# A change to a kernel

A Trainium2 kernel in raw Bass. Each change is traced through the code before it is run; then its result is given, and at the end why.

## The inputs

From the reference program:

~~~python
kernel_name = 'mk_early_fusion_d1_tok_img768_r4_b605f3'
~~~

The reference program's inputs, by name, type and shape:

~~~text
x: float32 [32, 3, 96, 96]
txt: float32 [32, 128, 192]
L0_tok_ln_gamma: float32 [3840]
L0_tok_ln_beta: float32 [3840]
L0_tok_W: float32 [192, 3840]
L0_tok_b: float32 [192]
L0_attn_w_key: float32 [512, 192]
L0_attn_w_value: float32 [512, 192]
L0_attn_w_query: float32 [512, 192]
L0_attn_w_gate: float32 [8, 192]
L0_attn_w_out: float32 [192, 512]
L0_ffn_norm_w: float32 [192]
L0_ffn_router_w: float32 [8, 192]
L0_ffn_gate_w: float32 [8, 384, 192]
L0_ffn_up_w: float32 [8, 384, 192]
L0_ffn_down_w: float32 [8, 192, 384]
~~~

## The kernel

This version passes the check below. Parts that the changes do not touch are left out, as marked.

~~~python
import itertools
from contextlib import ExitStack
import concourse.bass as bass
from concourse import mybir
ALU = mybir.AluOpType
ACT = mybir.ActivationFunctionType
AX = mybir.AxisListType
F32 = mybir.dt.float32
F32R = mybir.dt.float32r
BF16 = mybir.dt.bfloat16
I32 = mybir.dt.int32
U32 = mybir.dt.uint32
P = 128
B = 32
D = 192
DH = 96
GRID = 6
NPATCH = GRID * GRID
CH = 3
PARTS = 5
PFEAT = 16 * 16 * PARTS * CH
SEQ = 164
TQ = 4
TILES = SEQ // TQ
PTILES = NPATCH // TQ
CHUNK = 16
TEXT0 = 2 * CHUNK
HEAD_S = 3 * CHUNK
CT_TILES = CHUNK // TQ
CHUNKS = -(-SEQ // CHUNK)
NH = 8
DK = 64
SPAD = CHUNKS * CHUNK
NE = 8
DE = 384
FC = DE // P
REGION = TILES * P + P
SLOTS = TILES * 2 + NE - 1
TAB = SLOTS + 2
D1 = P
D2 = D - P
LN_EPS = 1e-5
RMS_EPS = 1e-6
DECAY = 0.95
WRITE = 0.1
C_KEY, C_TOK = 0, CHUNKS
# ... lines 47 to 49 left out
C_SLOT = C_EXP + NE
C_DEST = C_SLOT + TAB
C_PAD = C_DEST + TILES
C_EPS = C_PAD + 2
C_SEL = C_EPS + 2
C_PICK = C_SEL + TQ
C_ONE = C_PICK + CHUNK
C_ALL = C_ONE + 2
WCOLS = 30
# ... lines 59 to 67 stand in the diff
UNITS = DOWN_UNITS + 3 * NE
# ... lines 69 to 75 stand in the diff
    def __init__(self, eng, sem):
        self.eng, self.sem, self.base, self.n = eng, sem, 0, 0
    def mark(self, ins):
        self.n += 1
        return ins.then_inc(self.sem, 1)
    def wait(self):
        self.eng.wait_ge(self.sem, self.base + self.n)
    def wait_apart(self):
        self.wait()
        self.eng.nop(nofuse=True)
    def link(self, ins):
        self.mark(ins)
        self.wait()
def build(nc, pixels, bands, text, W, bias, attn_w, par, norm_w, router_w, gu_w, down_w, consts, out):
    with ExitStack() as ctx:
# ... lines 91 to 100 left out
        def sb(name, shape, dt=F32):
            n = 4 if dt != BF16 else 2
            for s in shape[1:]:
                n *= s
            return at(name, shape, dt, room(n))
        def sem(name):
            return ctx.enter_context(nc.semaphore(name))
# ... lines 108 to 115 left out
        wkT = aw[0:DH, 0:1024].rearrange("p (m f) -> p m f", m=2)
        wvT = aw[0:DH, 1024:2048].rearrange("p (m f) -> p m f", m=2)
# ... lines 118 to 121 left out
        x0T = at("x0T", [DH, 2, SPAD], F32, r_gh + 15872)
        sqjunk = at("sqjunk", [P, CH, 16, 32], BF16, r_gh + 17280 + 1536)
        k0T, v0T = (at(n, [P, 4, SPAD], F32, r_gh + 17280 + 2816 * i) for i, n in enumerate(("k0T", "v0T")))
        r_wd = r_w + NE * 3 * 2 * DE * 4
        wa = at("wa", [P, NE * 3 * 2 * DE], F32R, r_w)
        wa5 = wa[:].rearrange("p (e r w f) -> p e r w f", e=NE, r=3, w=2)
        wd = at("wd", [P, NE * FC * 2 * D], F32R, r_wd)
        wd4 = wd[:].rearrange("p (g h d) -> p g h d", h=2, d=D)
        ring = [at(f"ring{i}", [P, DE], F32, r_gh + 18688 + 1536 * i) for i in range(RING)]
# ... lines 131 to 135 left out
        keysT = at("keysT", [DH, 2, CHUNKS, P], F32, r_kv)
        valsT = at("valsT", [DH, 2, CHUNKS, P], F32, r_kv + 2 * CHUNKS * P * 4)
# ... lines 138 to 159 left out
        wts = sb("wts", [P, TILES * 2])
        esum = sb("esum", [P, TILES])
# ... lines 162 to 164 left out
        cst = sb("cst", [P, C_ALL])
        ident = sb("ident", [P, P])
# ... lines 167 to 170 left out
        onesf = sb("onesf", [P, P])
        qpar = sb("qpar", [P, Q_ALL])
# ... lines 173 to 179 stand in the diff
        gpick = sb("gpick", [P, CHUNKS, CHUNK])
        gsum = sb("gsum", [P, CHUNKS])
        kgate = sb("kgate", [P, CHUNKS])
        sc = sb("sc", [P, 3, 12])
# ... lines 184 to 186 left out
        stats = sb("stats", [P, 9, 6])
        mvt = sb("mvt", [P, TILES, 2])
        lt = sb("lt", [P, 6, TILES])
        std1, rstd1, den1, a1, b1, aD = (lt[:, k, :] for k in range(6))
# ... lines 191 to 193 left out
        rs = sb("rs", [P, CHUNKS, 2, 4])
# ... lines 195 to 198 left out
        top8 = sb("top8", [P, CHUNKS * 4 * 8])
# ... lines 200 to 215 left out
        ydram = nc.dram_tensor("ydram", [2 * TOKENS + 4 * P, D], F32, kind="Internal").ap()
        bank = [ctx.enter_context(nc.psum_tensor(f"bank{i}", [P, 512], F32)) for i in range(5)]
        pair = ctx.enter_context(nc.psum_tensor("pair", [P, 1024], F32))
# ... lines 219 to 227 left out
        s_rawd, s_rawm = sem("raw_down_in"), [sem(f"raw_main_in{e}") for e in range(NE)]
        s_rawr = [sem(f"raw_rest_in{i}") for i in range(RING)]
# ... lines 230 to 235 left out
        s_sq = sem("squares")
        s_pat, s_patout, s_pv, s_psd = sem("patch_mm"), sem("patch_read"), sem("patch_var"), sem("patch_std")
        s_ptok = sem("patch_tokens")
        s_v0, s_sd0, s_x0n, s_x0t, s_x0T = (sem(n) for n in ("var0", "std0", "x0_norm", "x0T_mm", "x0T_out"))
        s_wqc, s_rw8, s_h1, s_zpad = sem("queries_centred"), sem("router_in"), sem("text_normed"), sem("pads_zeroed")
        s_rsel, s_pick, s_head = sem("selection_ready"), sem("selection_mm"), sem("selection_out")
        s_k0, s_k0out, s_k0head, s_v0head = (sem(n) for n in ("projection_mm", "projection_out", "key_head_out", "value_head_out"))
        s_kv, s_kvout, s_vvout, s_g8, s_g8out, s_gs, s_kgr = (sem(n) for n in (
            "kv_mm", "keys_out", "vals_out", "gate_mm", "gate_out", "gate_picked", "gate_ready"))
        s_v1, s_sd1, s_r1 = sem("var1"), sem("std1"), sem("rstd1")
        s_t, s_xT = sem("xT_mm"), sem("xT_out")
# ... lines 247 to 253 left out
        s_hi, s_lo, s_cnt = sem("expert_high"), sem("expert_low"), sem("counts_ready")
# ... lines 255 to 259 left out
        s_ht, s_hth, s_htl, s_dn, s_y = (sem(n) for n in (
            "hiddenT_mm", "hiddenT_high", "hiddenT_low", "down_mm", "y_ready"))
# ... lines 262 to 269 stand in the diff
        def seat(h):
            return NH // 2 * (h % 2) + h // 2
        def wcol(dr):
            return 6 * (dr + 1) + (0, 0, 3, 6)[dr + 1]
        def pipeline(eng, step, parts, ahead, peel=0):
# ... lines 275 to 281 left out
            with eng.Fori(0, n) as i:
                for b in range(2):
# ... lines 284 to 289 stand in the diff
            return 32 * (c // XBUF)
        def unit(n):
# ... lines 292 to 309 stand in the diff
                sp.dma_start(wraw[:, 15 * i:15 * i + 15, :], W[:, 15 * i:15 * i + 15, :]).then_inc(s_wraw[i], 16)
            for i in range(2):
                sp.dma_start(imgT[:, 2 * i:2 * i + 2], pixels[:, 2 * i:2 * i + 2]).then_inc(s_img[i], 16)
            for i in range(2):
                sp.dma_start(band[i][:], bands[:, i]).then_inc(s_band[i], 16)
            sp.dma_start(imgT[:, 4:6], pixels[:, 4:6]).then_inc(s_img[2], 16)
            sp.dma_start(hres3[:, PTILES:TILES, :], text).then_inc(s_txt, 16)
            sp.wait_ge(s_wprep, 1)
            sp.wait_ge(s_row, 1)
            for q in range(TQ):
                sp.dma_start(x0[32 * q:32 * q + 32, :], text[32 * q]).then_inc(s_x0, 16)
            sp.dma_start(imgT[:, 6:8], pixels[:, 6:8]).then_inc(s_img[3], 16)
            sp.dma_start(aw[:], attn_w).then_inc(s_attw, 16)
# ... lines 323 to 331 stand in the diff
            for r in range(2 * NE):
                if r >= RING:
                    sp.wait_ge(s_lo, DOWN_UNITS + 3 * ((r - RING) // 2) + (r - RING) % 2 + 2)
                for half in range(2):
                    sp.dma_start(ring[r % RING][64 * half:64 * half + 64, :], gu_w[P:D, r // 2, r % 2]).then_inc(s_rawr[r % RING], 16)
            sp.dma_start(disp[NE * REGION:NE * REGION + P, :], zrow[:]).then_inc(s_zf, 16)
# ... lines 338 to 347 left out
            def load_slot(s, b, first=False):
# ... lines 349 to 351 left out
                row = sp.value_load(tab[0:1, 0, bass.ds(s, 1)], min_val=0, max_val=NE * REGION)
# ... lines 353 to 356 left out
            with sp.Fori(0, SLOTS // 2 - 1) as i:
                for b in range(2):
                    load_slot(2 * i + 2 + b, b)
            if SLOTS % 2:
# ... lines 361 to 367 stand in the diff
                sp.wait_ge(s_out[side], 16 * 2 * -(-TILES // GROUP))
        @block.scalar
        def _(act):
            steps = Steps(act, s_act)
            act.dma_start(qpar[:], par).then_inc(s_par, 16)
            act.dma_start(cst[:], consts).then_inc(s_cst, 16)
# ... lines 374 to 388 left out
                square(sqjunk[:, :, 0:8, 0:16], band[i % 2][:, :, 8:16, 16 * j + 8:16 * j + 24], 12 * j + 3 * i + 2)
                square(sqjunk[:, :, 0:8, 0:16], band[(i + 1) % 2][:, :, 0:8, 16 * j + 8:16 * j + 24], 12 * j + 3 * i + 3)
            def projection(n):
                act.wait_ge(s_k0, n + 1)
                to = (k0T, v0T)[n // 2]
                nc.scalar.copy(to[:, 2 * (n % 2):2 * (n % 2) + 2, TEXT0:SPAD],
                               bank[PROJ_BANK[n]][:, 0:2 * (SPAD - TEXT0)].rearrange("p (k s) -> p k s", k=2)).then_inc(s_k0out, 1)
# ... lines 396 to 408 stand in the diff
                act.wait_ge(s_pv, p + 1)
                nc.scalar.activation(sd2[:, p:p + 1], sd2[:, 16 + p:17 + p], ACT.Sqrt).then_inc(s_psd, 1)
# ... lines 411 to 414 left out
                if 0 < p < 5:
                    add_norm(p - 1)
                if p == 4:
# ... lines 418 to 439 stand in the diff
                    act.wait_ge(s_nu, c - 1)
# ... lines 441 to 451 stand in the diff
                if c >= 2:
                    act.wait_ge(s_nu, c - 1)
                nc.scalar.activation(crow[c % 2][:], bank[7][:, D:D + XC], ACT.Copy,
                                     scale=kgate[:, c:c + 1]).then_inc(s_rows, 1)
                nc.scalar.copy(arow[c % 2][:], bank[7][:, 0:D]).then_inc(s_rows, 1)
# ... lines 457 to 460 left out
            def std2(c):
# ... lines 462 to 464 left out
                nc.scalar.activation(sq[:, 1, 0:nt(c)], v, ACT.Sqrt, scale=1.0 + RMS_EPS,
                                     bias=cst[:, C_EPS + 1:C_EPS + 2]).then_inc(s_sd2, 1)
            def norm2(c):
# ... lines 468 to 475 left out
                for j in range(n):
                    nc.scalar.activation(xfd[c % XBUF][:, j, 0:D], hres3[:, 4 * c + j, :], ACT.Identity,
                                         scale=rs[:, c, 1, j:j + 1], bias=bb[:, c, 1, j:j + 1]).then_inc(s_xf, 1)
            def add_norm2(c):
                for j in range(nt(c)):
# ... lines 481 to 502 stand in the diff
            for c in range(CHUNKS):
                if c + 1 < CHUNKS:
                    xT_out(c + 1, 0)
# ... lines 506 to 519 left out
                std2(c)
                if c == 0:
# ... lines 522 to 527 stand in the diff
                    nc.scalar.copy(xh[b][:], bank[5][:, 0:2 * P]).then_inc(s_xh, 1)
                if "s" in parts:
# ... lines 530 to 534 left out
                if "t" in parts:
# ... lines 536 to 538 left out
                        act.wait_ge(s_y, k - 2)
                    nc.scalar.copy(ylo[o][:], bank[6 + o][:, D:2 * D]).then_inc(s_ylo, 1)
# ... lines 541 to 550 stand in the diff
            pool.memset(onesf[:], 1.0).then_inc(s_pool, 1)
            pool.memset(ident[:], 0.0).then_inc(s_pool, 1)
# ... lines 553 to 583 left out
        def _(pe):
# ... lines 585 to 615 left out
            def project(dst, w, hp, a, b):
                for m in range(2):
                    ins = pe.matmul(dst, w[:, m, P * hp:P * hp + P], x0T[:, m, a:b], start=(m == 0), stop=(m == 1))
                return ins
            def values_of(h, m, which):
                o = 64 * (h % 2)
                return ((wq, k0T), (woT, v0T))[which][0][o:o + 64, h // 2, DH * m:DH * m + DH]
            def text_kv(which, hp):
                w = SPAD - TEXT0
                if hp >= 2:
                    pe.wait_ge((s_kvout, s_vvout)[which], 2 * hp - 2)
                elif which:
                    pe.wait_ge(s_kvout, 2 * hp + 6)
                for m in range(2):
                    for o in range(2):
                        ins = pe.matmul(bank[4 + 2 * (hp % 2) + o][0:DH, w * m:w * m + w], values_of(2 * hp + o, m, which),
                                        (k0T, v0T)[which][64 * o:64 * o + 64, hp, TEXT0:SPAD], start=True, stop=True)
                        if m:
                            ins.then_inc(s_kv, 1)
            def head_kv(which, hp):
                for m in range(2):
                    for o in range(2):
                        ins = pe.matmul(bank[4 + 2 * which + o][0:DH, 192 * m:192 * m + 192].rearrange(
                                            "p (c f) -> p c f", c=3)[:, :, CHUNK * hp:CHUNK * hp + CHUNK],
                                        values_of(2 * hp + o, m, which), (k0T, v0T)[which][64 * o:64 * o + 64, hp, 0:HEAD_S],
# ... lines 641 to 646 stand in the diff
            for m in range(2):
                ins = pe.transpose(bank[2][0:DH, P * m:P * m + P], x0n[:, DH * m:DH * m + DH], ident[:])
            ins.then_inc(s_x0t, 1)
            patch(7)
            pe.wait_ge(s_attw, 16)
            pe.wait_ge(s_x0T, 1)
            for n in range(4):
                w = SPAD - TEXT0
                for k in range(2):
                    ins = project(bank[PROJ_BANK[n]][:, w * k:w * k + w], (wkT, wvT)[n // 2], 2 * (n % 2) + k, TEXT0, SPAD)
                ins.then_inc(s_k0, 1)
            patch(8)
            pe.wait_ge(s_patout, 8)
            pe.wait_ge(s_k0out, 4)
# ... lines 661 to 701 stand in the diff
                for k in range(4):
                    pe.transpose(bank[7][:, DH * k:DH * k + DH], (keysT, valsT)[k // 2][:, k % 2, c, :], ident[0:DH, 0:DH])
# ... lines 704 to 722 left out
            def ranks(c):
# ... lines 724 to 726 left out
                pe.matmul(o, onesb[:], ecs[:, :, 0:nt(c)], start=False, stop=True).then_inc(s_pf, 1)
            def state(c):
                pe.wait_ge(s_ns, c + 1)
                for m in range(2):
# ... lines 731 to 737 stand in the diff
            rows(0)
# ... lines 739 to 832 left out
        def _(v):
# ... lines 834 to 863 left out
            v.tensor_scalar(rw8[:], rw8[:], rwm[:], None, ALU.subtract).then_inc(s_router, 1)
            st.mark(v.memset(eb[:], 0.0))
            st.link(v.memset(smask[:], 1.0))
            st.mark(v.memset(smask[:, :, 0:1], 0.0))
# ... lines 868 to 873 stand in the diff
            v.memset(x0T[:], 0.0).then_inc(s_zpad, 1)
            st.wait()
# ... lines 876 to 881 left out
            st.link(v.tensor_copy(zrow[:, D + 1:DROW], cst[:, C_PAD:C_PAD + 2]))
            mean, var, q = (sd2[:, 25 + k:26 + k] for k in range(3))
# ... lines 884 to 895 stand in the diff
                                       op0=ALU.mult, op1=ALU.add).then_inc(s_patout, 1)
            def patch_norm(p):
                i, j = p // 3, p % 3
                t, inv = tmp[p % 2], sd2[:, 28 + p % 2:29 + p % 2]
                v.wait_ge(s_patout, p + 1)
                v.wait_ge(s_psd, p + 1)
                st.link(v.reciprocal(inv, sd2[:, p:p + 1]))
                for q4 in range(4):
                    tt = GRID * (3 * (q4 // 2) + i) + 3 * (q4 % 2) + j
                    a, o = 32 * q4, 32 * (tt % TQ)
                    ins = v.scalar_tensor_tensor(out=hres3[o:o + 32, tt // TQ, :], in0=t[a:a + 32, :],
                                                 scalar=inv[a:a + 32, :], in1=constb[a:a + 32, :],
                                                 op0=ALU.mult, op1=ALU.add)
                ins.then_inc(s_ptok, 1)
            def bn1(tiles, at):
                for t in tiles:
                    st.mark(v.bn_stats(stats[:, t - at, :], hres3[:, t, :]))
                st.wait_apart()
                for t in tiles:
# ... lines 915 to 938 stand in the diff
                if 0 < p < 5:
                    scale1(p - 1)
                if p == 4:
# ... lines 942 to 948 left out
                    v.tensor_tensor(wq, wq, wqm[:].unsqueeze(2).to_broadcast([P, 4, D]), ALU.subtract).then_inc(s_wqc, 1)
                if p == 5:
                    v.wait_ge(s_sd0, 1)
                    st.link(v.reciprocal(sx[:, 2:3], sx[:, 0:1]))
                    v.wait_ge(s_v0, 1)
# ... lines 954 to 981 stand in the diff
                                    cst[:, C_PICK:C_PICK + CHUNK].unsqueeze(1).to_broadcast([P, CHUNKS, CHUNK]), ALU.mult))
# ... lines 983 to 990 stand in the diff
                v.wait_ge(s_kv, 3 * NH + NH + g - 1)
                v.tensor_copy(valsT[:, :, 0:3, 64 * g:64 * g + 64],
                              bank[6 + g][0:DH, 0:384].rearrange("p (m c s) -> p m c s", m=2, c=3)).then_inc(s_vvout, 1)
            v.wait_ge(s_kvout, NH + 2)
            v.memset(bank[4][0:DH, 0:2 * XC], 0.0).then_inc(s_st0, 1)
            st.wait()
# ... lines 997 to 1049 left out
            def places(c):
# ... lines 1051 to 1062 left out
                v.scalar_tensor_tensor(out=posu[x][:, 0:2 * n], in0=fi, scalar=float(REGION), in1=rk,
                                       op0=ALU.mult, op1=ALU.add).then_inc(s_pos, 1)
            def scale2(c):
                n = nt(c)
                v.wait_ge(s_sd2, c + 1)
                st.link(v.reciprocal(rs[:, c, :, 0:n], sq[:, :, 0:n]))
                st.mark(v.tensor_scalar(a2[:, c, 0:n], rs[:, c, 0, 0:n], 1.0, None, ALU.add))
# ... lines 1070 to 1091 stand in the diff
                    low(n)
                residual(c)
# ... lines 1094 to 1122 left out
            st.link(v.tensor_tensor(slotf[:, 1, :], slotf[:, 1, :], slotf[:, 2, :], ALU.add))
            st.link(v.tensor_scalar(slotf[:, 1, :], slotf[:, 1, :], float(P), float(NE * REGION), ALU.mult, ALU.min))
            st.link(v.tensor_scalar(slotf[:, 0, :], slotf[:, 0, :], float(NE - 1), None, ALU.min))
# ... lines 1126 to 1131 stand in the diff
                    v.scalar_tensor_tensor(out=dest[:, bass.ds(k + 2, 1)], in0=xs[b][:, 2 * P:2 * P + 1],
                                           scalar=slotf[:, 0, bass.ds(k + 2, 1)],
                                           in1=xs[b][:, 2 * P + 1 + b:2 * P + 2 + b],
                                           op0=ALU.not_equal, op1=ALU.add).then_inc(s_dest, 1)
                    v.wait_ge(s_xh, k + 3)
                    v.tensor_tensor(xl[b][:], bank[5][:, 0:2 * P], xh[b][:].bitcast(F32), ALU.subtract).then_inc(s_xlo, 1)
# ... lines 1138 to 1141 left out
                if "h" in parts:
                    v.wait_ge(s_hth, k + 1)
                    v.tensor_tensor(htl[b][:], bank[4][:, 0:DE], hth[b][:].bitcast(F32), ALU.subtract).then_inc(s_htl, 1)
                if "t" in parts:
                    o = 1 - b
                    v.wait_ge(s_ylo, k)
                    if not isinstance(k, int) or k > 2:
# ... lines 1149 to 1170 stand in the diff
                            ins = v.scalar_tensor_tensor(out=t, in0=y, scalar=wts[:, 2 * a + k:2 * a + k + 1], in1=t,
                                                         op0=ALU.mult, op1=ALU.add)
# ... lines 1173 to 1180 left out
def shape_constants():
# ... lines 1182 to 1191 left out
    for k in range(24):
        dr, s = k // 6 - 1, k // 3 % 2
        inner = (right if s == 0 else ~right) if dr in (0, 1) else np.zeros(P, bool)
# ... lines 1195 to 1201 stand in the diff
    c[:, C_PICK:C_PICK + CHUNK] = step[:, None] == np.arange(CHUNK)[None]
    c[0, C_ONE + 1] = 1.0
    c[:, C_EPS] = LN_EPS
# ... lines 1205 to 1269 left out
~~~

## The check

Each version is built for the chip and then run in the instruction-level simulator with its race detector on. The run must end, and the outputs must be finite and agree with the reference within bounds. A version can fail by a data race, a semaphore race, a deadlock, NaN or inf, wrong values, a read of memory that it has not written, or a refusal by the build. The simulator fills memory that was never written with NaN and refuses most reads of bytes that still belong to an earlier tile.

## Change 1, to the kernel above

~~~diff
--- before.py
+++ after.py
@@ -59,9 +59,11 @@
 Q_GATE, Q_NORM, Q_GB = 0, 2 * P, 2 * P + 2
 Q_ALL = Q_GB + 2 * WCOLS
 EARLY = (0, 1, 2, 5, 6)
+LATE = (3, 4, 7, 8)
 DROW = D + 3
 TOKENS = B * SEQ
 GROUP = 4
+LOADS = (0, 1, 2, 4, 8, 12, 16, 20, 24, 28, 32, 36, 40, 41)
 XC = D + NE
 AC = XC + NE
 DOWN_UNITS = 4
@@ -69,7 +71,8 @@
 RING = 3
 PATCH_BANK = (0, 1, 5, 6)
 PROJ_BANK = (4, 7, 2, 3)
-LN_GROUPS = ((9, 17), (17, 25), (25, 33), (33, 41), (0, 9))
+LN_GROUPS = (range(9, 17), range(17, 25), range(25, 33), range(33, 41), EARLY, LATE)
+NORMED = tuple(t for g in LN_GROUPS for t in g)
 XBUF = 3
 TURNS = 2 * CHUNKS
 class Steps:
@@ -173,7 +176,7 @@
         wgR = qpar[0:DH, Q_GATE:Q_NORM].rearrange("p (m f) -> p m f", m=2)
         nwab = qpar[:, Q_NORM:Q_GB]
         gb = qpar[:, Q_GB:Q_ALL].rearrange("p (c k) -> p c k", k=2)
-        selr = sb("selr", [P, 2, PTILES, TQ])
+        selr = sb("selr", [P, 2, PTILES + 3, TQ])
         wqm = sb("wqm", [P, 4])
         rwm = sb("rwm", [NE, 1])
         rwsc = sb("rwsc", [DH, 2, NE])
@@ -262,8 +265,9 @@
         s_ylo = sem("down_low_out")
         s_exp, s_w, s_dest, s_dnow = (sem(n) for n in (
             "softmax_exp", "weights_ready", "result_rows", "result_rows_copied"))
-        s_yg = [sem(f"results_in{i}") for i in range(-(-TILES // GROUP))]
+        s_yg = [sem(f"results_in{i}") for i in range(len(LOADS) - 1)]
         s_fin, s_out = sem("final_ready"), [sem("out_stored_sp"), sem("out_stored_act")]
+        y_rows = ydram[0:2 * TOKENS, :].rearrange("(p n k) d -> p n (k d)", n=TILES, k=2)
         out_q = out.rearrange("b (n q) d -> q b n d", q=TQ)
         hres3 = hres.rearrange("p (n d) -> p n d", d=D)
         block = ctx.enter_context(nc.Block())
@@ -284,6 +288,13 @@
                     step(2 * i + (lo + b), b)
             for k in range(lo + 2 * n, last + 1):
                 step(k, k % 2, there(k))
+        def of_group(row, g):
+            if g < 4:
+                return row[:, LN_GROUPS[g][0]:LN_GROUPS[g][-1] + 1]
+            if g == 4:
+                return row[:, 0:7]
+            names = "p (a b) q -> p a b q" if len(row.shape) == 3 else "p (a b) -> p a b"
+            return row[:, 3:11].rearrange(names, b=4)[:, :, 0:2]
         def nt(c):
             return min(CT_TILES, TILES - CT_TILES * c)
         def scattered(c):
@@ -292,18 +303,19 @@
             k = n - DOWN_UNITS
             return None if k < 0 else (k // 3, k % 3)
         def turn_units(t):
-            return range(t * UNITS // TURNS, (t + 1) * UNITS // TURNS)
-        def load_results(eng, t):
-            n = min(GROUP, TILES - t)
+            n = UNITS - DOWN_UNITS
+            return range(DOWN_UNITS + max(0, t - 1) * n // (TURNS - 1), DOWN_UNITS + t * n // (TURNS - 1))
+        def load_results(eng, g):
+            t, n = LOADS[g], LOADS[g + 1] - LOADS[g]
             eng.dma_start(yall[:, 2 * D * t:2 * D * (t + n)].rearrange("p (n w) -> p n w", n=n),
-                          ydram[2 * P * t:2 * P * (t + n), :].rearrange("(n p k) d -> p n (k d)", p=P, k=2)
-                          ).then_inc(s_yg[t // GROUP], 16)
+                          y_rows[:, t:t + n, :]).then_inc(s_yg[g], 16)
         def store_results(eng, side):
             for t in range(0, TILES, GROUP):
                 n = min(GROUP, TILES - t)
                 eng.wait_ge(s_fin, t + n)
                 for q in (2 * side, 2 * side + 1):
                     eng.dma_start(out_q[q][:, t:t + n, :], hres3[32 * q:32 * q + 32, t:t + n, :]).then_inc(s_out[side], 16)
+        head_bank = (bank[0][:, 0:4 * HEAD_S], bank[2][:, P:P + 4 * HEAD_S])
         @block.sync
         def _(sp):
             for i in range(2):
@@ -323,9 +335,10 @@
             for i in range(2):
                 sp.wait_ge(s_sq, 12 + 9 * i)
                 sp.dma_start(band[i][:], bands[:, 2 + i]).then_inc(s_band[2 + i], 16)
+                if i == 0:
+                    sp.dma_start(wd4[:, :, 1, :].bitcast(F32), down_w).then_inc(s_rawd, 16)
             sp.wait_ge(s_sq, 30)
             sp.wait_ge(s_pat, PTILES)
-            sp.dma_start(wd4[:, :, 1, :].bitcast(F32), down_w).then_inc(s_rawd, 16)
             for e in range(NE):
                 sp.dma_start(wa5[:, e, 1].bitcast(F32), gu_w[0:P, e]).then_inc(s_rawm[e], 16)
             sp.wait_ge(s_kv, 4 * NH)
@@ -361,7 +374,7 @@
                 load_slot(SLOTS - 1, 0)
             for b in range(2):
                 sp.wait_ge(s_ys[b], 16 * ((SLOTS + 1 - b) // 2))
-            for g in range(0, TILES, 2 * GROUP):
+            for g in range(0, len(LOADS) - 1, 2):
                 load_results(sp, g)
             store_results(sp, 0)
             for side in range(2):
@@ -396,13 +409,29 @@
             act.wait_ge(s_wprep, 1)
             act.wait_ge(s_row, 1)
             squares(0)
+            def high(n):
+                if unit(n) is None:
+                    if n == 0:
+                        act.wait_ge(s_rawd, 16)
+                    g = slice(6 * n, 6 * n + 6)
+                    ins = nc.scalar.copy(wd4[:, g, 0, :], wd4[:, g, 1, :].bitcast(F32))
+                else:
+                    e, k = unit(n)
+                    if k == 0:
+                        act.wait_ge(s_rawm[e], 16)
+                        ins = nc.scalar.activation(wa5[:, e, 0], wa5[:, e, 1].bitcast(F32), ACT.Copy, scale=nwab[:, 0:1])
+                    else:
+                        r = 2 * e + k - 1
+                        act.wait_ge(s_rawr[r % RING], 32 * (r // RING + 1))
+                        ins = nc.scalar.activation(wa5[:, e, 2, k - 1], ring[r % RING][:], ACT.Copy, scale=nwab[:, 1:2])
+                ins.then_inc(s_hi, 1)
             def std_text(g):
-                a, b = LN_GROUPS[g]
                 act.wait_ge(s_v1, g + 1)
-                nc.scalar.activation(std1[:, a:b], mvt[:, a:b, 1], ACT.Sqrt, bias=cst[:, C_EPS:C_EPS + 1]).then_inc(s_sd1, 1)
+                nc.scalar.activation(of_group(std1, g), of_group(mvt[:, :, 1], g), ACT.Sqrt,
+                                     bias=cst[:, C_EPS:C_EPS + 1]).then_inc(s_sd1, 1)
             def add_norm(g):
                 act.wait_ge(s_r1, g + 1)
-                for t in range(*LN_GROUPS[g]):
+                for t in LN_GROUPS[g]:
                     nc.scalar.activation(hres3[:, t, :], hres3[:, t, :], ACT.Identity, scale=a1[:, t:t + 1],
                                          bias=b1[:, t:t + 1]).then_inc(s_h1, 1)
             for p in range(9):
@@ -418,22 +447,30 @@
                     act.wait_ge(s_v0, 1)
                     nc.scalar.activation(sx[:, 0:1], mv0[:, 1:2], ACT.Sqrt, bias=cst[:, C_EPS:C_EPS + 1]).then_inc(s_sd0, 1)
                 if p == 7:
+                    std_text(4)
                     for n in range(4):
                         projection(n)
+                if 4 < p < 7:
+                    for n in range(2):
+                        high(2 * (p - 5) + n)
             def keys(h):
                 act.wait_ge(s_kv, h + 1)
                 nc.scalar.copy(keysT[:, :, 2:CHUNKS, CHUNK * seat(h):CHUNK * seat(h) + CHUNK],
                                bank[4 + h % 4][0:DH, 0:2 * (SPAD - TEXT0)].rearrange("p (m c s) -> p m c s", m=2, s=CHUNK)
                                ).then_inc(s_kvout, 1)
-            std_text(4)
             for h in range(NH):
                 keys(h)
+            std_text(5)
+            nc.scalar.preload_act_table_set("sigmoid_and_others")
             act.wait_ge(s_pick, 1)
             add_norm(4)
             act.wait_ge(s_k0, 5)
-            nc.scalar.copy(k0T[:, :, 0:HEAD_S], bank[4][:, 0:4 * HEAD_S].rearrange("p (k s) -> p k s", k=4)).then_inc(s_k0head, 1)
+            nc.scalar.copy(k0T[:, :, 0:HEAD_S], head_bank[0].rearrange("p (k s) -> p k s", k=4)).then_inc(s_k0head, 1)
+            act.wait_ge(s_pick, 2)
+            add_norm(5)
             act.wait_ge(s_gs, 1)
             nc.scalar.activation(kgate[:], gsum[:], ACT.Sigmoid).then_inc(s_g8out, 1)
+            nc.scalar.preload_act_table_set("sqrt_and_others")
             def xT_out(c, half):
                 act.wait_ge(s_t, 2 * c + half + 1)
                 if c >= 2:
@@ -441,11 +478,11 @@
                 w = P * min(2, nt(c) - 2 * half)
                 nc.scalar.copy(xT[c % 2][:, :, 256 * half:256 * half + w],
                                bank[1][0:DH, :].rearrange("p (m s) -> p m s", m=2)[:, :, 0:w]).then_inc(s_xT, 1)
+            xT_out(0, 0)
             for g in range(2):
                 act.wait_ge(s_kv, 2 * NH + NH + g - 1)
                 nc.scalar.copy(keysT[:, :, 0:3, 64 * g:64 * g + 64],
                                bank[4 + g][0:DH, 0:384].rearrange("p (m c s) -> p m c s", m=2, c=3)).then_inc(s_kvout, 1)
-            xT_out(0, 0)
             xT_out(0, 1)
             def rows(c):
                 act.wait_ge(s_rt, c + 1)
@@ -481,22 +518,6 @@
                     t = hres3[:, 4 * c + j, :]
                     nc.scalar.activation(t, t, ACT.Identity, scale=a2[:, c, j:j + 1],
                                          bias=bb[:, c, 0, j:j + 1]).then_inc(s_upd, 1)
-            def high(n):
-                if unit(n) is None:
-                    if n == 0:
-                        act.wait_ge(s_rawd, 16)
-                    g = slice(6 * n, 6 * n + 6)
-                    ins = nc.scalar.copy(wd4[:, g, 0, :], wd4[:, g, 1, :].bitcast(F32))
-                else:
-                    e, k = unit(n)
-                    if k == 0:
-                        act.wait_ge(s_rawm[e], 16)
-                        ins = nc.scalar.activation(wa5[:, e, 0], wa5[:, e, 1].bitcast(F32), ACT.Copy, scale=nwab[:, 0:1])
-                    else:
-                        r = 2 * e + k - 1
-                        act.wait_ge(s_rawr[r % RING], 32 * (r // RING + 1))
-                        ins = nc.scalar.activation(wa5[:, e, 2, k - 1], ring[r % RING][:], ACT.Copy, scale=nwab[:, 1:2])
-                ins.then_inc(s_hi, 1)
             act.wait_ge(s_kgr, 1)
             rows(0)
             rows(1)
@@ -522,6 +543,9 @@
                     norm2(0)
             norm2(CHUNKS - 1)
             add_norm2(CHUNKS - 1)
+            act.wait_ge(s_w, 1)
+            nc.scalar.activation(top8[:, 0:8 * TILES], top8[:, 0:8 * TILES], ACT.Exp).then_inc(s_exp, 1)
+            nc.scalar.preload_act_table_set("silu_and_others")
             def step(k, b, parts="xsht"):
                 if "x" in parts:
                     act.wait_ge(s_xst, k + 3)
@@ -541,10 +565,8 @@
             pipeline(act, step, "xsht", (2, 1, 0, -1), peel=2)
             for b in range(2):
                 act.wait_ge(s_ys[b], 16 * ((SLOTS + 1 - b) // 2))
-            for g in range(GROUP, TILES, 2 * GROUP):
+            for g in range(1, len(LOADS) - 1, 2):
                 load_results(act, g)
-            act.wait_ge(s_w, 1)
-            nc.scalar.activation(top8[:, 0:8 * TILES], top8[:, 0:8 * TILES], ACT.Exp).then_inc(s_exp, 1)
             store_results(act, 1)
         @block.gpsimd
         def _(pool):
@@ -641,6 +663,16 @@
                                         start=True, stop=True)
                         if m:
                             ins.then_inc(s_kv, 1)
+            def turn(c, half):
+                tiles = range(4 * c + 2 * half, 4 * c + min(nt(c), 2 * half + 2))
+                pe.wait_ge(s_h1, 1 + max(NORMED.index(t) for t in tiles))
+                if c or half:
+                    pe.wait_ge(s_xT, 2 * c + half)
+                for jj, t in enumerate(tiles):
+                    for m in range(2):
+                        ins = pe.transpose(bank[1][0:DH, 256 * m + P * jj:256 * m + P * jj + P],
+                                           hres3[:, t, DH * m:DH * m + DH], ident[:])
+                ins.then_inc(s_t, 1)
             for p in range(1, 7):
                 patch(p)
             pe.wait_ge(s_x0n, 1)
@@ -661,41 +693,41 @@
             pe.wait_ge(s_wqc, 1)
             for hp in range(4):
                 text_kv(0, hp)
+            x0sel = bank[2][0:DH, 0:2 * NPATCH].rearrange("p (m n q) -> p m n q", m=2, q=TQ)
+            def pick(tiles):
+                a, n = tiles[0], len(tiles)
+                pe.matmul(x0sel[:, :, a:a + n, :], onesf[:, 0:DH], selr[:, 1, a:a + n].unsqueeze(1).to_broadcast([P, 2, n, TQ]),
+                          start=True, stop=False)
+                for t in tiles:
+                    for m in range(2):
+                        ins = pe.matmul(x0sel[:, m, t, :], hres3[:, t, DH * m:DH * m + DH], selr[:, 0, t, :],
+                                        start=False, stop=(t == tiles[-1] and m == 1))
+                return ins
             pe.wait_ge(s_rsel, 1)
+            pick(EARLY[0:3])
+            pick(EARLY[3:5]).then_inc(s_pick, 1)
+            pe.wait_ge(s_rsel, 2)
+            pick(LATE[0:2])
+            pick(LATE[2:4]).then_inc(s_pick, 1)
+            text_kv(1, 0)
+            pe.wait_ge(s_head, 1)
+            pe.wait_ge(s_patout, 9)
+            for which in range(2):
+                for hp in range(4):
+                    ins = project(head_bank[which][:, HEAD_S * hp:HEAD_S * hp + HEAD_S], (wkT, wvT)[which], hp, 0, HEAD_S)
+                ins.then_inc(s_k0, 1)
+            text_kv(1, 1)
             for m in range(2):
-                o = (NPATCH * m, NPATCH * m + NPATCH)
-                pe.matmul(bank[2][0:DH, o[0]:o[1]], onesf[:, 0:DH], selr[:, 1].rearrange("p n q -> p (n q)"),
-                          start=True, stop=False)
-                for n in range(PTILES):
-                    ins = pe.matmul(bank[2][0:DH, o[0] + TQ * n:o[0] + TQ * n + TQ], hres3[:, n, DH * m:DH * m + DH],
-                                    selr[:, 0, n, :], start=False, stop=(n == PTILES - 1))
-            ins.then_inc(s_pick, 1)
-            for hp in range(4):
-                if hp == 2:
-                    pe.wait_ge(s_head, 1)
-                    for m in range(2):
-                        ins = pe.matmul(bank[3][:, 0:SPAD], wgR[:, m, :], x0T[:, m, :], start=(m == 0), stop=(m == 1))
-                    ins.then_inc(s_g8, 1)
-                text_kv(1, hp)
+                ins = pe.matmul(bank[3][:, 0:SPAD], wgR[:, m, :], x0T[:, m, :], start=(m == 0), stop=(m == 1))
+            ins.then_inc(s_g8, 1)
+            turn(0, 0)
+            text_kv(1, 2)
+            text_kv(1, 3)
             for which in range(2):
+                pe.wait_ge((s_k0head, s_v0head)[which], 1)
                 pe.wait_ge(s_vvout, 6 + 2 * which)
                 for hp in range(4):
-                    ins = project(bank[4 + 2 * which][:, HEAD_S * hp:HEAD_S * hp + HEAD_S], (wkT, wvT)[which], hp, 0, HEAD_S)
-                ins.then_inc(s_k0, 1)
-            for which in range(2):
-                pe.wait_ge((s_k0head, s_v0head)[which], 1)
-                for hp in range(4):
                     head_kv(which, hp)
-            def turn(c, half):
-                tiles = range(4 * c + 2 * half, 4 * c + min(nt(c), 2 * half + 2))
-                pe.wait_ge(s_h1, 32 + min(9, tiles[-1] + 1))
-                if c or half:
-                    pe.wait_ge(s_xT, 2 * c + half)
-                for jj, t in enumerate(tiles):
-                    for m in range(2):
-                        ins = pe.transpose(bank[1][0:DH, 256 * m + P * jj:256 * m + P * jj + P],
-                                           hres3[:, t, DH * m:DH * m + DH], ident[:])
-                ins.then_inc(s_t, 1)
             def rows(c):
                 if c:
                     pe.wait_ge(s_rows, 2 * c)
@@ -731,7 +763,6 @@
                     ins = pe.matmul(bank[4][0:DH, XC * m:XC * m + XC], arow[c % 2][:, DH * m:DH * m + DH], crow[c % 2][:],
                                     start=False, stop=True, skip_group_check=True)
                 ins.then_inc(s_nu, 1)
-            turn(0, 0)
             turn(0, 1)
             pe.wait_ge(s_kvout, NH + 2)
             pe.wait_ge(s_vvout, NH + 2)
@@ -868,6 +899,7 @@
             st.mark(v.memset(top8[:], 0.0))
             st.mark(v.memset(rs[:], 1.0))
             st.mark(v.memset(mv0[:], 1.0))
+            st.mark(v.memset(mvt[:, 3:5, :], 1.0))
             for i in range(2):
                 st.mark(v.memset(nst[i][:], 0.0))
             st.mark(v.memset(ecs[:], 0.0))
@@ -884,12 +916,12 @@
             def patch_out(p):
                 i, j = p // 3, p % 3
                 acc = bank[PATCH_BANK[p % 4]]
+                v.wait_ge(s_sq, 4 * min(p + 1, 3) + 3 * max(0, p - 2))
+                st.link(v.tensor_reduce(var, sc[:, j, 3 * i + 1:3 * i + 5], AX.X, ALU.add))
+                st.link(v.tensor_scalar(var, var, 1.0 / PFEAT, LN_EPS, ALU.mult, ALU.add))
                 v.wait_ge(s_pat, p + 1)
-                v.wait_ge(s_sq, 4 * min(p + 1, 3) + 3 * max(0, p - 2))
-                st.mark(v.tensor_scalar(mean, acc[:, D:D + 1], -1.0 / PFEAT, None, ALU.mult))
-                st.link(v.tensor_reduce(var, sc[:, j, 3 * i + 1:3 * i + 5], AX.X, ALU.add))
+                st.link(v.tensor_scalar(mean, acc[:, D:D + 1], -1.0 / PFEAT, None, ALU.mult))
                 st.link(v.tensor_tensor(q, mean, mean, ALU.mult))
-                st.link(v.tensor_scalar(var, var, 1.0 / PFEAT, LN_EPS, ALU.mult, ALU.add))
                 v.tensor_tensor(sd2[:, 16 + p:17 + p], var, q, ALU.subtract).then_inc(s_pv, 1)
                 t = tmp[p % 2]
                 v.scalar_tensor_tensor(out=t[:], in0=sumwb, scalar=mean, in1=acc[:, 0:D],
@@ -915,24 +947,56 @@
                     ins = v.bn_aggr(mvt[:, t, :], stats[:, t - at, :])
                 return ins
             def stats1(g):
-                a, b = LN_GROUPS[g]
                 if g == 0:
                     v.wait_ge(s_txt, 16)
-                bn1(range(a, b), a).then_inc(s_v1, 1)
+                bn1(LN_GROUPS[g], LN_GROUPS[g][0]).then_inc(s_v1, 1)
             def scale1(g):
-                a, b = LN_GROUPS[g]
                 v.wait_ge(s_sd1, g + 1)
+                std, inv, den, a, b, decayed, tok = (of_group(x, g) for x in (
+                    std1, rstd1, den1, a1, b1, aD, cst[:, C_TOK:C_TOK + TILES]))
                 st.wait()
-                st.mark(v.reciprocal(rstd1[:, a:b], std1[:, a:b]))
-                st.link(v.tensor_scalar(den1[:, a:b], std1[:, a:b], 1.0, None, ALU.add))
-                st.mark(v.tensor_scalar(a1[:, a:b], rstd1[:, a:b], 1.0, None, ALU.add))
-                v.scalar_tensor_tensor(out=b1[:, a:b], in0=mvt[:, a:b, 0], scalar=-1.0, in1=rstd1[:, a:b],
-                                       op0=ALU.mult, op1=ALU.mult).then_inc(s_r1, 1)
-                st.link(v.reciprocal(den1[:, a:b], den1[:, a:b]))
-                st.mark(v.tensor_tensor(aD[:, a:b], den1[:, a:b], cst[:, C_TOK + a:C_TOK + b], ALU.mult))
+                st.link(v.reciprocal(inv, std))
+                ins = v.scalar_tensor_tensor(out=b, in0=of_group(mvt[:, :, 0], g), scalar=-1.0, in1=inv, op0=ALU.mult, op1=ALU.mult)
+                if g < 4:
+                    st.mark(ins)
+                else:
+                    st.link(ins)
+                    shape = [P, 7, TQ] if g == 4 else [P, 2, 2, TQ]
+                    sel = cst[:, C_SEL:C_SEL + TQ].unsqueeze(1)
+                    if g == 5:
+                        sel = sel.unsqueeze(1)
+                    st.mark(v.tensor_tensor(of_group(selr[:, 0], g), sel.to_broadcast(shape),
+                                            inv.unsqueeze(g - 2).to_broadcast(shape), ALU.mult))
+                    v.tensor_tensor(of_group(selr[:, 1], g), sel.to_broadcast(shape),
+                                    b.unsqueeze(g - 2).to_broadcast(shape), ALU.mult).then_inc(s_rsel, 1)
+                v.tensor_scalar(a, inv, 1.0, None, ALU.add).then_inc(s_r1, 1)
+                st.link(v.tensor_scalar(den, std, 1.0, None, ALU.add))
+                st.link(v.reciprocal(den, den))
+                st.mark(v.tensor_tensor(decayed, den, tok, ALU.mult))
+            def low(n):
+                v.wait_ge(s_hi, n + 1)
+                if unit(n) is None:
+                    raw = wd4[:, 6 * n:6 * n + 6, 1, :]
+                    ins = v.tensor_tensor(raw, raw.bitcast(F32), wd4[:, 6 * n:6 * n + 6, 0, :].bitcast(F32), ALU.subtract)
+                else:
+                    e, k = unit(n)
+                    if k == 0:
+                        raw = wa5[:, e, 1]
+                        ins = v.scalar_tensor_tensor(out=raw, in0=raw.bitcast(F32), scalar=nwab[:, 0:1],
+                                                     in1=wa5[:, e, 0].bitcast(F32), op0=ALU.mult, op1=ALU.subtract)
+                    else:
+                        both = wa5[64:P, e, 2, k - 1, :]
+                        ins = v.scalar_tensor_tensor(out=both, in0=ring[(2 * e + k - 1) % RING][64:P, :], scalar=nwab[64:P, 1:2],
+                                                     in1=both.bitcast(F32), op0=ALU.mult, op1=ALU.subtract)
+                ins.then_inc(s_lo, 1)
             for p in range(9):
+                if p > 5:
+                    patch_norm(p - 1)
+                if p == 8:
+                    v.wait_ge(s_ptok, 8)
+                    st.mark(v.bn_stats(stats[:, 7, :], hres3[:, 7, :]))
                 patch_out(p)
-                if p:
+                if 0 < p < 6:
                     patch_norm(p - 1)
                 if p < 4:
                     stats1(p)
@@ -954,28 +1018,37 @@
                     v.tensor_scalar(x0n[:], x0[:], mv0[:, 0:1], sx[:, 2:3], ALU.subtract, ALU.mult).then_inc(s_x0n, 1)
                 if p == 6:
                     v.wait_ge(s_ptok, 6)
-                    st.mark(bn1(EARLY, 0))
+                    bn1(EARLY, 0).then_inc(s_v1, 1)
                     v.wait_ge(s_x0t, 1)
                     v.wait_ge(s_zpad, 1)
                     v.tensor_copy(x0T[:, :, NPATCH:SEQ].rearrange("p m (n q) -> p m q n", q=TQ),
                                   bank[2][0:DH, 0:2 * P].rearrange("p (m q n) -> p m q n", m=2, q=TQ)).then_inc(s_x0T, 1)
+                if p == 7:
+                    scale1(4)
+                if 4 < p < 7:
+                    for n in range(2):
+                        low(2 * (p - 5) + n)
             patch_norm(8)
             v.wait_ge(s_ptok, PTILES)
-            st.wait()
-            bn1([t for t in range(PTILES) if t not in EARLY], 0).then_inc(s_v1, 1)
-            scale1(4)
-            v.wait_ge(s_r1, 5)
-            sel = cst[:, C_SEL:C_SEL + TQ].unsqueeze(1).to_broadcast([P, PTILES, TQ])
-            st.mark(v.tensor_tensor(selr[:, 0], sel, rstd1[:, 0:PTILES].unsqueeze(2).to_broadcast([P, PTILES, TQ]), ALU.mult))
-            v.tensor_tensor(selr[:, 1], sel, b1[:, 0:PTILES].unsqueeze(2).to_broadcast([P, PTILES, TQ]), ALU.mult).then_inc(s_rsel, 1)
+            for t in (3, 4, 8):
+                st.mark(v.bn_stats(stats[:, t, :], hres3[:, t, :]))
+            st.wait_apart()
+            for t in LATE:
+                ins = v.bn_aggr(mvt[:, t, :], stats[:, t, :])
+            ins.then_inc(s_v1, 1)
+            scale1(5)
             def vals(h):
                 v.wait_ge(s_kv, NH + h + 1)
                 v.tensor_copy(valsT[:, :, 2:CHUNKS, CHUNK * seat(h):CHUNK * seat(h) + CHUNK],
                               bank[4 + h % 4][0:DH, 0:2 * (SPAD - TEXT0)].rearrange("p (m c s) -> p m c s", m=2, s=CHUNK)
                               ).then_inc(s_vvout, 1)
-            v.wait_ge(s_pick, 1)
+            v.wait_ge(s_pick, 2)
             v.tensor_copy(x0T[:, :, 0:NPATCH], bank[2][0:DH, 0:2 * NPATCH].rearrange("p (m s) -> p m s", m=2)).then_inc(s_head, 1)
-            for h in range(4):
+            for h in range(2):
+                vals(h)
+            v.wait_ge(s_k0, 6)
+            v.tensor_copy(v0T[:, :, 0:HEAD_S], head_bank[1].rearrange("p (k s) -> p k s", k=4)).then_inc(s_v0head, 1)
+            for h in range(2, 4):
                 vals(h)
             v.wait_ge(s_g8, 1)
             st.link(v.tensor_tensor(gpick[:], bank[3][:, 0:SPAD].rearrange("p (c s) -> p c s", s=CHUNK),
@@ -983,8 +1056,6 @@
             v.tensor_reduce(gsum[:], gpick[:], AX.X, ALU.add).then_inc(s_gs, 1)
             for h in range(4, NH):
                 vals(h)
-            v.wait_ge(s_k0, 6)
-            v.tensor_copy(v0T[:, :, 0:HEAD_S], bank[6][:, 0:4 * HEAD_S].rearrange("p (k s) -> p k s", k=4)).then_inc(s_v0head, 1)
             v.wait_ge(s_g8out, 1)
             v.tensor_tensor(kgate[:], kgate[:], cst[:, C_KEY:C_KEY + CHUNKS], ALU.mult).then_inc(s_kgr, 1)
             for g in range(2):
@@ -1070,22 +1141,6 @@
                 v.scalar_tensor_tensor(out=bb[:, c, :, 0:n], in0=mv2[:, 0:n, 0].unsqueeze(1).to_broadcast([P, 2, n]),
                                        scalar=-1.0, in1=rs[:, c, :, 0:n], op0=ALU.mult, op1=ALU.mult).then_inc(s_s2, 1)
                 v.wait_ge(s_s2, c + 1)
-            def low(n):
-                v.wait_ge(s_hi, n + 1)
-                if unit(n) is None:
-                    raw = wd4[:, 6 * n:6 * n + 6, 1, :]
-                    ins = v.tensor_tensor(raw, raw.bitcast(F32), wd4[:, 6 * n:6 * n + 6, 0, :].bitcast(F32), ALU.subtract)
-                else:
-                    e, k = unit(n)
-                    if k == 0:
-                        raw = wa5[:, e, 1]
-                        ins = v.scalar_tensor_tensor(out=raw, in0=raw.bitcast(F32), scalar=nwab[:, 0:1],
-                                                     in1=wa5[:, e, 0].bitcast(F32), op0=ALU.mult, op1=ALU.subtract)
-                    else:
-                        both = wa5[64:P, e, 2, k - 1, :]
-                        ins = v.scalar_tensor_tensor(out=both, in0=ring[(2 * e + k - 1) % RING][64:P, :], scalar=nwab[64:P, 1:2],
-                                                     in1=both.bitcast(F32), op0=ALU.mult, op1=ALU.subtract)
-                ins.then_inc(s_lo, 1)
             mask(0)
             for c in range(CHUNKS):
                 for n in turn_units(2 * c):
@@ -1126,6 +1181,16 @@
             st.mark(v.tensor_copy(tab[:, 0, :], slotf[:, 1, :]))
             v.tensor_copy(tab[:, 1, :], slotf[:, 0, :]).then_inc(s_tab, 1)
             st.wait()
+            t4 = top8[:].rearrange("p (c j e) -> p c j e", j=4, e=8)
+            t3 = top8[:, 0:8 * TILES].rearrange("p (n e) -> p n e", e=8)
+            st.link(v.tensor_tensor(t4, t4, rs[:, :, 1, :].unsqueeze(3).to_broadcast([P, CHUNKS, 4, 8]), ALU.mult))
+            st.link(v.tensor_copy(esum[:], t3[:, :, 0]))
+            v.tensor_tensor(t3, t3, esum[:].unsqueeze(2).to_broadcast([P, TILES, 8]), ALU.subtract).then_inc(s_w, 1)
+            v.wait_ge(s_exp, 1)
+            st.link(v.tensor_reduce(esum[:], t3, AX.X, ALU.add))
+            st.link(v.reciprocal(esum[:], esum[:]))
+            st.link(v.tensor_tensor(wts[:].rearrange("p (n k) -> p n k", k=2), t3[:, :, 0:2],
+                                    esum[:].unsqueeze(2).to_broadcast([P, TILES, 2]), ALU.mult))
             def step(k, b, parts="xght"):
                 if "x" in parts:
                     v.wait_ge(s_xst, k + 3)
@@ -1149,22 +1214,13 @@
                         v.wait_ge(s_ys[o], 8 * (k - 1 - o))
                     v.tensor_tensor(ysb[o][:], bank[6 + o][:, 0:D], ylo[o][:], ALU.add).then_inc(s_y, 1)
             pipeline(v, step, "xght", (2, 1, 0, -1), peel=2)
-            t4 = top8[:].rearrange("p (c j e) -> p c j e", j=4, e=8)
-            t3 = top8[:, 0:8 * TILES].rearrange("p (n e) -> p n e", e=8)
-            st.link(v.tensor_tensor(t4, t4, rs[:, :, 1, :].unsqueeze(3).to_broadcast([P, CHUNKS, 4, 8]), ALU.mult))
-            st.link(v.tensor_copy(esum[:], t3[:, :, 0]))
-            v.tensor_tensor(t3, t3, esum[:].unsqueeze(2).to_broadcast([P, TILES, 8]), ALU.subtract).then_inc(s_w, 1)
-            v.wait_ge(s_exp, 1)
-            st.link(v.tensor_reduce(esum[:], t3, AX.X, ALU.add))
-            st.link(v.reciprocal(esum[:], esum[:]))
-            st.link(v.tensor_tensor(wts[:].rearrange("p (n k) -> p n k", k=2), t3[:, :, 0:2],
-                                    esum[:].unsqueeze(2).to_broadcast([P, TILES, 2]), ALU.mult))
             v.wait_ge(s_upd, TILES)
             for n in range(TILES):
-                if n % GROUP == 0:
-                    v.wait_ge(s_yg[n // GROUP], 16)
                 if n % 2 == 0:
                     pair = range(n, min(n + 2, TILES))
+                    for a in pair:
+                        if a in LOADS:
+                            v.wait_ge(s_yg[LOADS.index(a)], 16)
                     for k in range(2):
                         for a in pair:
                             t, y = hres[:, D * a:D * (a + 1)], yall[:, 2 * D * a + D * k:2 * D * a + D * k + D]
@@ -1195,7 +1251,7 @@
         c[:, C_STAT + k] = 1.0 + inner
     c[:, C_EXP:C_EXP + NE] = np.arange(NE)
     c[:, C_SLOT:C_SLOT + TAB] = np.arange(TAB)
-    c[:, C_DEST:C_DEST + TILES] = 2 * (P * np.arange(TILES)[None] + p[:, None])
+    c[:, C_DEST:C_DEST + TILES] = 2 * (np.arange(TILES)[None] + TILES * p[:, None])
     c[:, C_PAD] = 2 * (TOKENS + p)
     c[:, C_PAD + 1] = 2 * (TOKENS + P + p)
     c[:, C_SEL:C_SEL + TQ] = p[:, None] == B * np.arange(TQ)[None]
~~~

### Trace

1. The hunks in diff order.
- Constants: `LATE`, `LOADS`, `LN_GROUPS` as ranges and tuples with six groups, `NORMED`.
- `selr` grows to PTILES + 3 = 12 tiles. `s_yg` has 13 semaphores. `y_rows`, `of_group`, `turn_units`, `load_results` and `head_bank` are new or changed.
- SP: the `down_w` DMA moves up, between the two band reloads; result loads go by index of `LOADS`.
- ACT: `high` moves up and is called at p = 5, 6; std_text(4) at p = 7, std_text(5) after keys; table preloads; k0 head read from bank 0; `xT_out(0, 0)` before the head keys; Exp before the slot pipeline.
- PE: `turn` moves up, `pick` splits in two, head projections go to banks 0 and 2, `turn(0, 0)` comes early.
- DVE: memset of `mvt`, reordered `patch_out`, new `scale1`, `low` moved, LATE statistics split, softmax moved before the pipeline, final waits by `LOADS`.
- Constants: C_DEST becomes 2·(n + 41·p).

2. Result layout. Token (p, n), choice k is written at row 2·(n + 41p) + k. `y_rows` is "(p n k) d -> p n (k d)" with n = 41, so row = 82p + 2n + k. These agree. TOKENS = 32·164 = 5248 = 128·41. Each load writes `yall[:, 384t:384(t+n)]`, as the final reads expect. `LOADS` has 14 entries, so 13 loads: SP takes 0, 2, ..., 12, ACT 1, ..., 11. Final waits test a in LOADS for a in the pair: pair (0,1) waits loads 0 and 1, (2,3) waits load 2, (4,5) load 3, (40,) load 12. `LOADS.index(41)` is not reached. The load starts 0,1,2,4,...,36,40 all lie in some pair. Both queues first wait for both s_ys totals, so the scattered rows have landed.

3. `turn_units`. UNITS = 28, n = 24, TURNS: CHUNKS = 11, so 22. t = 0: range(4, 4). t = 1: range(4, 4 + 24//21 = 5). t = 2: range(5, 4 + 48//21 = 6). t = 21: range(4 + 480//21 = 26, 28). For t = 0 the precedence is `max(0, -1) * n // 21` = 0. Units 4..27 each occur once; units 0..3 run at p = 5, 6 as 0,1 and 2,3. ACT does p=5: high(0), high(1); p=6: high(2), high(3). DVE does the same with low. SP waits on s_lo keep DOWN_UNITS + 3e + k + 1 counting: r=3 waits 4+0+0+2 = 6, which is unit 5 = (0, 1), r=0. The numbering holds.

4. Does the early `down_w` DMA overwrite live bytes? It writes wd from r_w + 8·3·2·384·4 = r_w + 73728, with size 8·3·2·192·4 = 36864 bytes. Previously it waited for s_sq ≥ 30 and s_pat ≥ 9, so something in that region was read by squares or patch matmuls, or the order only served the following DMAs. Now it waits s_sq ≥ 12 only. Aliases at r_w are in omitted lines (imgT, band). After s_sq ≥ 12 all of squares(0..2)'s first band might be done, while imgT is still read by PE until s_pat 9. Whether imgT or bands lie in [r_w + 73728, r_w + 110592) is not printed. The moved line is a deliberate one; the allocations decide and are not shown.

5. `high(0)` on ACT at p = 5 waits s_rawd ≥ 16. SP issues it after s_sq ≥ 12, which ACT's squares supply by p = 2. It also follows `aw` and earlier DMAs on SP. No cycle arises: SP's waits before it are s_wprep, s_row and s_sq ≥ 12. DVE low(0) waits s_hi 1, which ACT gives after its p = 5 body. ACT at p=5 needs s_pv 6, given by DVE patch_out(5) before. ACT p=6 first needs s_pv 7 from DVE patch_out(6), which follows low(0), low(1) in DVE order; those need only ACT p=5. DVE patch_norm(5) at p=6 needs s_psd 6, given at ACT p=5. It closes.

6. DVE order at p = 6..8. p = 6: patch_norm(5), patch_out(6), then `s_ptok` ≥ 6 and bn1(EARLY). EARLY tiles 0,1,2,5,6: patch p with i=p//3, j=p%3 fills tt = 6(3a+i)+3b+j, a,b in {0,1}. Tile 0..: p=0: tt 0,3,18,21, tiles 0,0,4,5. p = 1: 1,4,19,22, tiles 0,1,4,5. p=2: 2,5,20,23, tiles 0,1,5,5. p=3: 6,9,24,27, tiles 1,2,6,6. p=4: 7,10,25,28, tiles 1,2,6,7. p=5: 8,11,26,29, tiles 2,2,6,7. p=6: 12,15,30,33, tiles 3,3,7,8. p=7: 13,16,31,34, tiles 3,4,7,8. p=8: 14,17,32,35, tiles 3,4,8,8. Tile 7 holds tt 28..31: from p=4,5,6,7. So after patch_norm(7), at the start of p = 8, s_ptok = 8 and tile 7 is complete; its bn_stats goes to `stats[:, 7, :]`. Tiles 3, 4, 8 follow patch_norm(8). Correct.

7. Is `stats` reused wrongly? bn1(EARLY, 0) uses slots 0,1,2,5,6, at p = 6. Text groups use slots 0..7 at p<4. Slot 7 is written at p=8, read after `st.wait_apart`. patch_out(8) in between does not touch stats. Slot 8 exists, since there are 9.

8. patch_norm(p-1) now precedes patch_out(p) for p > 5. tmp[p%2]: patch_norm(7) reads tmp[1], patch_out(8) writes tmp[0], whose reader patch_norm(6) ran before. patch_norm waits s_psd p: for p=8, patch_norm(7) needs s_psd 8, from ACT p = 7, which needs s_pv 8 from patch_out(7). ACT p=7 then runs std_text(4) which waits s_v1 ≥ 5, from p = 6. Its sqrt is followed by projections needing PE s_k0. DVE p=7: patch_out(7), then scale1(4) waits s_sd1 ≥ 5, given by ACT p = 7. This needs s_pv 8 from patch_out(7), just issued. Fine. PE's s_k0 needs patch(7) (needs a bank freed by s_patout 4, likely) and s_x0T from DVE p = 6. Closes.

9. `of_group` for group 4: columns 0..6 with 3 and 4 as filler. `mvt[:, 3:5]` is memset to 1.0, so Sqrt is finite; ACT writes std1 0..6. Group 5: row[:, 3:11] split as b=4, taking offsets 0,1: columns 3,4,7,8. A = 2, giving shape [P,2,2]. Columns 9,10 are skipped. `mvt[:, :, 1]` is a strided [P, 41] view; slicing and rearranging (a b) with stride 2 is regular. For `selr[:, 0]`, [P, 12, 4], 3:11 fits. `inv.unsqueeze(g - 2)`: g=4 gives axis 2, [P,7,1]; g=5 gives axis 3, [P,2,2,1]. `sel` is [P,1,4] then [P,1,1,4]. Shapes agree.

10. Is anything from group 4 raced by group 5's rewrite of columns 3 and 4? Group 4's a1,b1 columns 3,4 are filler; add_norm(4) on ACT reads only EARLY columns. scale1(5) writes selr 3,4,7,8. PE's first pick reads `selr[:, 1, 0:3]`, `selr[:, 0, t]`, then 5:7. Disjoint. std_text(5) writes std1 columns 3,4,7,8 on ACT after s_v1 ≥ 6; DVE read std1 0..6 in scale1(4), including `den` after s_r1. bn_aggr of LATE incremented s_v1 later and lies behind st waits, so scale1(4)'s reads are linked. mvt columns 3,4 are rewritten by bn_aggr after ACT's std_text(4) read them: DVE waited s_sd1 ≥ 5 in scale1(4). Closed.

11. Does s_r1 cover b for ACT? In scale1, b is marked (g<4) and a increments s_r1. ACT sees s_r1 when `a` completes; `b` was issued before on the same in-order engine. For g<4 b is only marked, not linked. The Trainium skill describes a strict FIFO for VectorE; the earlier version likewise issued a marked a1 before b1's s_r1. a reads inv, which is linked. For g ≥ 4 the marked selr[0] before selr[1]'s s_rsel has that pattern again.

12. PE picks: bank 2, x0sel [96, 2, 9, 4] over columns 0:72. First pick(0,1,2): matmul start=True over columns of tiles 0..2 for both m; then accumulate. pick(5,6) starts with start=True in the same bank: bits of the whole bank are cleared, but the earlier group is finished; data stays. Group flags: stop is only on the last tile and m=1, yet the columns for other tiles had start=True and no stop. Before, the stop came once per m on the last tile, other columns likewise carried none, and the bank-wide group was closed. Now m=0 and m=1 share one start. The next start clears only bits. The read by DVE after s_pick 2 sees sums. `tiles[0]` for LATE[0:2] is 3,4 contiguous; 7,8 contiguous. Moving operand selr broadcast [P,2,n,4] matches the output [96,2,n,4].

13. Bank 2's latest earlier user: projection n = 2 (PROJ_BANK[2] = 2) read by ACT before s_k0out 4, which PE waits on. Head values: `head_bank[1]` is bank 2 columns 128:320, written after s_head, so x0 columns 0:72 have been read. Bank 0 holds patches p%4==0, last p = 8; PE waits s_patout ≥ 9. Bank 0 read by ACT after s_k0 5. The gate uses bank 3 (projection 3, read). Later users of bank 0/2 after `turn` lie in lines left out; PE waits for s_k0head and s_v0head before head_kv, so they come later.

14. head_kv writes banks 4,5 (which=0) and 6,7 (which=1). Bank 4,5 were read by vals(h) with h%4 = 0,1: the last are vals(4), vals(5), s_vvout 6. Banks 6,7: vals(6), (7), s_vvout 8. The waits `6 + 2 * which` are kept. text_kv(1, 0) waits s_kvout ≥ 6, (1,1) waits 8. text_kv(1,2) waits s_vvout ≥ 2, (1,3) waits 4. Good.

15. Deadlock test. ACT after keys: std_text(5) needs s_v1 6, from DVE after patch 8, no later need. add_norm(4) needs s_pick 1 and s_r1 5. ACT s_k0 ≥ 5 needs PE past s_head, which needs DVE's s_pick 2, which needs scale1(5), needing s_sd1 6: given. PE text_kv(0) needs keys on ACT: given. add_norm(5) next, s_gs: DVE vals(0), vals(1), s_k0 6, v0 head, vals(2), vals(3), g8. PE text_kv(1,1) gives vals 2,3; s_g8 follows. PE turn(0,0) waits s_h1 ≥ 1 + max index in NORMED of tiles 0,1: NORMED has 32 text, then 0,1,2,5,6, so 34: given by add_norm(4). turn(0,1): tiles 2,3; 3 is index 37, wait 38, add_norm(5). ACT xT_out(0,0) comes before head keys; PE turn(0,1) waits s_xT 1. Bank 1 for turn(0,0): patch bank 1 last used p=5, read. Closed. DVE's tail: vals 4..7 need text_kv(1,2), (1,3), which follow turn(0,0), already satisfiable.

16. add_norm rewrites hres3 in place: tile t after s_pick. EARLY after pick 1 reads only EARLY: pick(0,1,2),(5,6). Does DVE still read tiles 0,1,2,5,6? No. LATE after s_pick 2.

17. NORMED order equals ACT's s_h1 order: groups 0..3 during p, then 4, 5. Does DVE or another engine wait on s_h1 with old numbering? Only omitted lines could; old last value 41 is unchanged.

18. Softmax moved before the slot pipeline. `top8` written in the routing; rs second row from scale2, complete. ACT Exp waits s_w 1 after add_norm2; DVE waits s_exp 1. s_w fires after s_tab, so SP can start loads. ACT's Exp precedes pipeline; no step needs it earlier. DVE's residual and s_upd for ACT's add_norm2 do not depend. `wts` and `esum` are separate buffers. The pool may read top8 for the slot table, but only in lines left out; top8 ran through rewriting only at the end before. The DVE slot computation precedes it. Pool scatter or position work reads posu. Table preloads: `silu_and_others`, `sigmoid_and_others`, `sqrt_and_others` change only the active set.

19. patch_out: `st.link` on var before s_pat; `sd2` var columns were read by the previous patch_out's tensor_tensor with s_pv, unmarked in st. The new first instruction overwrites var while that earlier subtract is the reader. Likewise mean is overwritten after the earlier scalar_tensor_tensor read it, with two links in between. At p>5 patch_norm lies between. It closes by DVE's waits on its own later steps in between: `st.wait_apart` in bn1 or the `st.link` in patch_norm.

20. low/high on wd: group slices 6n, 4·6 = 24 = NE·FC. Fine. Early write of wd4[:, :, 0] by ACT at p = 5 also depends on the region of step 4: PE may still be reading imgT for patches 6..8, and the squares 12..30 read bands. If wd held them, this would be a race. nwab is not read for down units.

21. Forecast: no printed line shows a fault. The riskiest new access is the early `down_w` load into wd, whose aliases are unprinted; the printed sqjunk, x0T and ring bases lie in the r_gh region, not r_w. The pick grouping is closed by whole-group completion. The likely result is a pass.

Verdict before the run: it passes the check (chance of passing: 69 in 100).

### Result

The version failed with a data race.

~~~text
RaceCondition: Single-core race (core 0)
WRITE(v0T_59) without proper synchronization with prior op READ(v0T_59) which is PE instruction #329, but this WRITE is only synchronized with PE instructions through #326.
Prior Instruction I-1987 :  PE Matmult out=[dt.float32@pair_set+656:[[1024, 96], [1, 144]]] in=[dt.float32@v0T_59_set+208:[[704, 64], [1, 144]], dt.float32@aw_53_set+3104:[[3584, 64], [1, 96]]] start_tensor_calc=True stop_tensor_calc=True tile_size=(64, 128) tile_position=(0, 0)  update:S[kv_mm]++1
Current Instruction I-3621 : DVE TensorCopy wait:S[projection_mm]>=6 out=[dt.float32@v0T_59_set:[[704, 128], [176, 4], [1, 48]]] in=[dt.float32@bank2_set+128:[[512, 128], [1, 192]]]  update:S[value_head_out]++1
~~~

## Trying a fix

The message sets a DVE write of v0T (I-3621, the head copy, waiting for projection_mm at 6) against a PE read at offset 208 (I-1987, #329); the wait covers PE only through #326. A partition row has 176 columns per k, so 208 is k = 1, column 32: `text_kv(1, 1)`, reading columns TEXT0 = 32 to 175. The copy writes columns 0 to HEAD_S - 1 = 47 of every k, so 32 to 47 are shared. PE issues `text_kv(1, 1)`, `(1, 2)` and `(1, 3)` after s_k0's sixth increment. The change set this off by moving the copy up behind `vals(1)`. The write needs the last text read behind it: s_kv at 16, which `vals(7)` waits for. Moving the copy there keeps the early projections. The key copy is safe: `text_kv(0, 3)` precedes s_k0's fifth increment.

~~~diff
--- before.py
+++ after.py
@@ -1045,9 +1045,5 @@
             v.wait_ge(s_pick, 2)
             v.tensor_copy(x0T[:, :, 0:NPATCH], bank[2][0:DH, 0:2 * NPATCH].rearrange("p (m s) -> p m s", m=2)).then_inc(s_head, 1)
-            for h in range(2):
-                vals(h)
-            v.wait_ge(s_k0, 6)
-            v.tensor_copy(v0T[:, :, 0:HEAD_S], head_bank[1].rearrange("p (k s) -> p k s", k=4)).then_inc(s_v0head, 1)
-            for h in range(2, 4):
+            for h in range(4):
                 vals(h)
             v.wait_ge(s_g8, 1)
@@ -1057,4 +1053,6 @@
             for h in range(4, NH):
                 vals(h)
+            v.wait_ge(s_k0, 6)
+            v.tensor_copy(v0T[:, :, 0:HEAD_S], head_bank[1].rearrange("p (k s) -> p k s", k=4)).then_inc(s_v0head, 1)
             v.wait_ge(s_g8out, 1)
             v.tensor_tensor(kgate[:], kgate[:], cst[:, C_KEY:C_KEY + CHUNKS], ALU.mult).then_inc(s_kgr, 1)
~~~

`vals(7)` waits for s_kv at 16, the increment of the last matmul of `text_kv(1, 3)`, so all text reads of v0T precede the copy. No deadlock arises: PE waits for s_v0head only before `head_kv(1, ...)`, after all text matmuls, and `vals` needs no head copy. Bank 2 holds its columns until then on the printed lines. The remaining risk is a later fault hidden so far: the place of xT, written earlier now, is unprinted, and the moved softmax has not been reached. Chance of passing: 80 in 100.

The patched version passed the check.

The pass confirms that the moved copy was the fault and that no second one hid behind it in the simulator; the patched version was not run on a chip. It cures the race: the copy now follows every text read of `v0T`. It gives up the copy's overlap with the later value passes, one part of the change. No other printed place needs mending; the early projections and early `xT_out(0, 0)` stay.

## Why change 1 failed

The rule is the message's own: a write has to be ordered after an earlier read of the same bytes by another engine. Before the change all `text_kv(1, hp)` preceded the projections, and the copy followed `vals(7)`. On a chip the code points to no harm (not run): the shared columns yield only chunk 2 of `valsT`, which the later `valsT[:, :, 0:3, ...]` copies rewrite before PE passes `s_vvout` ≥ `NH + 2`.

The trace in hindsight. Step 15 listed "DVE vals(0), vals(1), s_k0 6, v0 head" and named PE's `text_kv(1,1)` as what gives vals 2 and 3, but used them only to test for deadlock. Step 13 checked `head_bank[1]`, the source of the moved copy, and never its destination `v0T`. No step asked whether the head copy and the text reads use the same columns, though `TEXT0` and `HEAD_S` are both printed.

Step 21 is false where it says that no printed line shows a fault: the moved copy, `text_kv`, `TEXT0` and `HEAD_S` are all printed. It made the `down_w` load the riskiest access; the moved `v0T` copy was the one that failed.

To carry over. When a copy is moved ahead of other work on the same buffer, list the column ranges it writes and the ranges still to be read, and find the wait that covers the last read that shares columns with the copy. Checking only its source bank and the absence of a deadlock is not enough.
